# A change to a kernel

A Trainium2 kernel in raw Bass. Each change is traced through the code before it is run; then its result is given, and at the end why.

## The inputs

From the reference program:

~~~python
kernel_name = 'mk_perceiver_d1_seqx_r8_0c5f5b'
~~~

The reference program's inputs, by name, type and shape:

~~~text
x: float32 [4, 32, 256]
ctx_512: float32 [4, 512, 64]
L0_xattn_Wq: float32 [256, 256]
L0_xattn_Wkv_expand: float32 [512, 64]
L0_xattn_Wout: float32 [256, 256]
L0_attn_Wq: float32 [256, 256]
L0_attn_bq: float32 [256]
L0_attn_Bq: float32 [16, 256]
L0_attn_Aq: float32 [256, 16]
L0_attn_Wk: float32 [256, 256]
L0_attn_bk: float32 [256]
L0_attn_Bk: float32 [16, 256]
L0_attn_Ak: float32 [256, 16]
L0_attn_Wv: float32 [256, 256]
L0_attn_bv: float32 [256]
L0_attn_Bv: float32 [16, 256]
L0_attn_Av: float32 [256, 16]
L0_attn_Wo: float32 [256, 256]
L0_attn_bo: float32 [256]
L0_attn_Bo: float32 [16, 256]
L0_attn_Ao: float32 [256, 16]
L0_ffn_router_w: float32 [32, 256]
L0_ffn_expert_bias: float32 [32]
L0_ffn_gate_w: float32 [32, 128, 256]
L0_ffn_up_w: float32 [32, 128, 256]
L0_ffn_down_w: float32 [32, 256, 128]
L0_ffn_shared_gate_w: float32 [128, 256]
L0_ffn_shared_up_w: float32 [128, 256]
L0_ffn_shared_down_w: float32 [256, 128]
~~~

## The kernel

This version passes the check below. Parts that the changes do not touch are left out, as marked.

~~~python
from contextlib import ExitStack
import concourse.bass as bass
from concourse import mybir
F32 = mybir.dt.float32
BF16 = mybir.dt.bfloat16
F32R = mybir.dt.float32r
ALU = mybir.AluOpType
ACT = mybir.ActivationFunctionType
AX_X = mybir.AxisListType.X
B, S, D, L = 4, 32, 256, 64
T = B * S
DC = D // 128
NH, HD = 16, 16
G = 4
NG = NH // G
V1 = HD + 1
R = 16
LORA_SCALE = 8.0 / R
SM_SCALE = HD ** -0.5
E, I, K = 32, 128, 4
CLIP = 7.0
WARM = (8, 0, 1, 1, 1, 1, 2, 1, 9, 1, 1, 0, 0, 0, 3, 1, 9, 1)
EPS = 1e-5
PAIRS = E // 2
GU = 4 * I
PAIR = DC * GU + 2 * D
RING = 4
RAW = 8
HI_LO = ((0, 0), (0, 1), (1, 0))
SENTINEL = 3e38
TINY = 1e-30
IDENT, HMASK, BIASQ, BIASK, BIASV, EBIAS, ROUTER = 0, 128, 132, 134, 136, 138, 170
SMALL = ROUTER + DC * E
CTX, WKV = 0, T
ONES, BO = 0, T
def build(nc, x, small, causal, ctx_kv, x_wq, x_wo, lora, rows, attn_w, shared_w, moe_w, out):
    with ExitStack() as ctx:
        def sb(name, shape, dt=F32):
            return ctx.enter_context(nc.sbuf_tensor(name, shape, dt))
        def pb(name):
            return ctx.enter_context(nc.psum_tensor(name, [128, 512], F32))
        def sem(name):
            return ctx.enter_context(nc.semaphore(name))
        x_sb = sb("x_sb", [T, D])
        small_sb = sb("small_sb", [128, SMALL])
        causal_sb = sb("causal_sb", [128, 128 + 2 * G * S], BF16)
        ctx_sb = sb("ctx_sb", [L, T + 2 * D])
        xwq_sb = sb("xwq_sb", [128, DC, D])
        xwo_sb = sb("xwo_sb", [128, DC, D])
        lora_sb = sb("lora_sb", [R, 2, 4, D])
        rows_sb = sb("rows_sb", [1, T + D])
        aw_sb = sb("aw_sb", [128, 4, DC * D])
        shared_sb = sb("shared_sb", [128, DC * 2 * I + D])
        gu_raw = sb("gu_raw", [128, RAW * DC * GU])
        gu_w = sb("gu_w", [128, RING, 2, DC * GU], F32R)
        dn_w = sb("dn_w", [128, PAIRS * 2 * D])
        ident = small_sb[:, IDENT:IDENT + 128]
        hmask = small_sb[:, HMASK:HMASK + G]
        stats = sb("stats", [T, 3, 6])
        moments = sb("moments", [T, 3, 2])
# ... lines 61 to 65 left out
        xnT = sb("xnT", [128, 3, DC, T])
        qT = sb("qT", [128, 2, DC, T])
# ... lines 68 to 76 left out
        x1 = sb("x1", [T, D])
        warm_sb = sb("warm_sb", [128, 512], BF16)
        x2 = sb("x2", [T, D])
# ... lines 80 to 98 left out
        gu_clip = sb("gu_clip", [T, 4, 2, 2, I])
# ... lines 100 to 104 left out
        bK, bV, bT, bQ, bS0, bS1, bO, bY = (pb(n) for n in ("bK", "bV", "bT", "bQ", "bS0", "bS1", "bO", "bY"))
# ... lines 106 to 108 left out
        bGU = (bT, bS0, bS1, bY)
        ld = {n: sem("ld_" + n) for n in ("x", "small", "causal", "ctx", "xwq", "xwo", "lora", "rows",
                                          "aw", "shared")}
# ... lines 112 to 127 left out
        v_psum = sem("v_psum")
        q_psum = sem("q_psum")
        k_ready = sem("k_ready")
        v_ready = sem("v_ready")
        q_ready = sem("q_ready")
        lora_psum = sem("lora_psum")
        lora_merged = sem("lora_merged")
# ... lines 135 to 146 left out
        x_ready = sem("x_ready")
# ... lines 148 to 161 left out
        xnT_parts_ready = sem("xnT_parts_ready")
# ... lines 163 to 169 left out
        def _(sp):
            for name, dst, src in (("x", x_sb, x), ("small", small_sb, small), ("causal", causal_sb, causal),
                                   ("lora", lora_sb, lora), ("aw", aw_sb, attn_w), ("xwo", xwo_sb, x_wo),
                                   ("rows", rows_sb, rows), ("shared", shared_sb, shared_w)):
                sp.dma_start(dst[:], src).then_inc(ld[name], 16)
            def load_gu(p, slot, j, before):
                if before is not None:
                    sp.wait_ge(ld_gu[j], before * 16)
                nc.sync.dma_start(gu_raw[:, bass.ds(slot * (DC * GU), DC * GU)], moe_w[:, bass.ds(p * PAIR, DC * GU)]
                                  ).then_inc(ld_gu[j], 16)
            def load_dn(p, j, before):
                if before is not None:
                    sp.wait_ge(ld_dn[j], before * 16)
                nc.sync.dma_start(dn_w[:, bass.ds(p * (2 * D), 2 * D)], moe_w[:, bass.ds(p * PAIR + DC * GU, 2 * D)]
                                  ).then_inc(ld_dn[j], 16)
            for p in range(RAW):
                load_gu(p, p, p % 2, p // 2 or None)
            for p in range(2):
                load_dn(p, p, None)
            with nc.sync.Fori(1, RAW // 2) as i:
                for u in range(2):
                    load_dn(i * 2 + u, u, i)
            with nc.sync.Fori(0, (PAIRS - RAW) // 2) as i:
                for u in range(2):
                    for c in range(DC):
                        sp.wait_ge(gu_lo_ready[c], i * 2 + (u + 1))
                    load_gu(i * 2 + (RAW + u), i * 2 + u, u, i + RAW // 2)
                    load_dn(i * 2 + (RAW + u), u, i + RAW // 2)
            sp.wait_ge(fin, 1)
            sp.dma_start(out, y_sb[:]).then_inc(stored, 16)
            sp.wait_ge(stored, 16)
        @block.gpsimd
        def _(pool):
            nc.gpsimd.memset(inv_sqrt_power[:], -0.5).then_inc(powers_set, 1)
            nc.gpsimd.memset(ln_floor[:], 2.0 ** -64).then_inc(powers_set, 1)
            nc.gpsimd.memset(v_heads[:], 0.0).then_inc(zeroed, 1)
            nc.gpsimd.memset(key[:, E:E + K], SENTINEL).then_inc(zeroed, 1)
            pool.wait_ge(zeroed, 2)
            for j in range(G):
                nc.gpsimd.memset(v_heads[j * S:(j + 1) * S, :, :, :, j, HD], 1.0).then_inc(zeroed, 1)
            pool.wait_ge(zeroed, 2 + G)
            pool.wait_ge(powers_set, 2)
            def inverse_sqrt(n):
                pool.wait_ge(var_ready, n + 1)
                nc.gpsimd.tensor_tensor(rstd[:, n:n + 1], var_eps[:, n:n + 1], inv_sqrt_power[:], ALU.pow
                                        ).then_inc(rstd_ready, 1)
            inverse_sqrt(0)
            def gu_low(p, slot, raw, c):
                pool.wait_ge(gu_hi_ready, p + 1)
                nc.gpsimd.tensor_tensor(gu_w[:, slot, 1, c * GU:(c + 1) * GU],
                                        gu_raw[:, bass.ds(raw * (DC * GU) + c * GU, GU)],
                                        gu_w[:, slot, 0, c * GU:(c + 1) * GU], ALU.subtract
                                        ).then_inc(gu_lo_ready[c], 1)
            for p in range(RING):
                if p == 2:
                    inverse_sqrt(1)
                for c in range(DC):
                    gu_low(p, p, p, c)
            inverse_sqrt(2)
            for p in range(RING, RAW):
                gu_low(p, p % RING, p, 0)
            with nc.gpsimd.Fori(0, (PAIRS - RAW) // RING) as i:
                for u in range(RING):
                    gu_low(i * RING + (RAW + u), u, i * RING + u, 0)
        @block.tensor
        def _(pe):
            def merge_lora(m, bank):
                for c in range(DC):
                    last = nc.tensor.matmul(bank[:, c * D:(c + 1) * D], lora_sb[:, 0, m, c * 128:(c + 1) * 128],
                                            lora_sb[:, 1, m, :], start=True, stop=True)
                last.then_inc(lora_psum, 1)
            def transpose_xn(n):
                pe.wait_ge(xn_ready, n + 1)
                for c in range(DC):
                    last = nc.tensor.transpose(bT[:, c * T:(c + 1) * T], xn[:, n, c * 128:(c + 1) * 128], ident)
                last.then_inc(xnT_psum, 1)
            def project_T(banks, side, w, a, done):
                for c in range(DC):
                    for k in range(DC):
                        last = nc.tensor.matmul(banks[c][:, side * c * T:(side * c + 1) * T],
                                                w[:, k, c * 128:(c + 1) * 128], xnT[:, a, k, :],
                                                start=(k == 0), stop=(k == DC - 1))
                    if c == DC - 1 or not side:
                        last.then_inc(done, 1)
            def keep_warm(bank, n):
                for _ in range(n):
                    nc.tensor.matmul(bank[:, :], warm_sb[:, 0:128], warm_sb[:, :], start=True, stop=True)
            def values(a, x_t, w, chunks):
                for b in range(B):
                    for k in range(chunks):
                        for j in range(G):
                            last = nc.tensor.matmul(
                                bV[j * S:(j + 1) * S, b * NG * HD:(b + 1) * NG * HD],
                                x_t(k)[:, b * S:(b + 1) * S],
                                w(k).rearrange("p (n j d) -> p n j d", j=G, d=HD)[:, :, j, :],
                                start=(k == 0), stop=(k == chunks - 1), skip_group_check=True)
                last.then_inc(v_psum, 1)
            def scores(a, g):
                r = slice(64 * g, 64 * g + 64)
                if a == 0:
                    nc.tensor.matmul(bS[g][:, 0:2 * G * S], causal_sb[:, 0:128], causal_sb[:, 128:],
                                     start=True, stop=False, skip_group_check=True)
                for c in range(DC):
                    for b in range(B):
                        last = nc.tensor.matmul(bS[g][b * S:(b + 1) * S, c * G * S:(c + 1) * G * S],
                                                qT[r, a, c, b * S:(b + 1) * S],
                                                k_heads[r, a, c, :, b * S:(b + 1) * S],
                                                start=(a == 1), stop=True, skip_group_check=True)
                last.then_inc(scores_ready, 1)
            def transpose_probs(a, g):
                pe.wait_ge(exp_ready, 2 * a + g + 1)
                for c in range(DC):
                    last = nc.tensor.transpose((bT, bK)[g][:, c * T:(c + 1) * T],
                                               probs[:, g, c * G * S:(c + 1) * G * S], ident)
                last.then_inc(probsT_psum, 1)
            def attend(a, g):
                pe.wait_ge(probsT_ready, 2 * a + g + 1)
                for c in range(DC):
                    n = 2 * c + g
                    for b in range(B):
                        last = nc.tensor.matmul(bO[b * S:(b + 1) * S, n * G * V1:(n + 1) * G * V1],
                                                probsT[:, g, c, b * S:(b + 1) * S], v_heads[:, a, b, n],
                                                start=True, stop=True, skip_group_check=True)
                last.then_inc(pv_ready, 1)
            def project_out(a, w):
                pe.wait_ge(heads_ready, a + 1)
                for c in range(DC):
                    last = nc.tensor.transpose(bT[:, c * T:(c + 1) * T], heads_out[:, a, c * 128:(c + 1) * 128], ident)
                last.then_inc(headsT_psum, 1)
                keep_warm(bS0, WARM[7 + 8 * a])
                pe.wait_ge(headsT_ready, a + 1)
                for c in range(DC):
                    last = nc.tensor.matmul(bY[:, 0:D], heads_outT[:, a, c, :], w[:, c, :],
                                            start=(a == 0 and c == 0), stop=(c == DC - 1))
                last.then_inc(y_psum, 1)
            pe.wait_ge(warm_set, 1)
            keep_warm(bS0, WARM[0])
            pe.wait_ge(ld["ctx"], 16)
            for c in range(DC):
                nc.tensor.matmul(bKK[c][:, 0:T], ctx_sb[:, WKV + c * 128:WKV + (c + 1) * 128],
                                 ctx_sb[:, CTX:CTX + T], start=True, stop=True).then_inc(k_psum, 1)
            pe.wait_ge(ld["small"], 16)
            keep_warm(bS0, WARM[1])
            transpose_xn(0)
            values(0, lambda k: ctx_sb[:, CTX:CTX + T], lambda k: ctx_sb[:, WKV + D:WKV + 2 * D], 1)
            keep_warm(bS0, WARM[2])
            pe.wait_ge(ld["xwq"], 16)
            pe.wait_ge(xnT_ready, 1)
            project_T((bQ, bQ), 1, xwq_sb, 0, q_psum)
            keep_warm(bO, WARM[3])
            pe.wait_ge(ld["causal"], 16)
            pe.wait_ge(q_ready, 1)
            pe.wait_ge(k_ready, 2)
            scores(0, 0)
            scores(0, 1)
            pe.wait_ge(ld["lora"], 16)
            merge_lora(0, bY)
            keep_warm(bO, WARM[4])
            transpose_probs(0, 0)
            transpose_probs(0, 1)
            merge_lora(1, bQ)
            keep_warm(bS0, WARM[5])
            pe.wait_ge(v_ready, 2)
            attend(0, 0)
            attend(0, 1)
            merge_lora(2, bV)
            keep_warm(bS0, WARM[6])
            pe.wait_ge(ld["xwo"], 16)
            pe.wait_ge(lora_merged, 1)
            project_out(0, xwo_sb)
            merge_lora(3, bO)
            keep_warm(bS0, WARM[8])
            transpose_xn(1)
            keep_warm(bS0, WARM[9])
            pe.wait_ge(xnT_ready, 2)
            aw = [aw_sb[:, m].rearrange("p (c n) -> p c n", c=DC) for m in range(4)]
            pe.wait_ge(lora_merged, 1)
            project_T(bKK, 0, aw[0], 1, k_psum)
            pe.wait_ge(lora_merged, 2)
            project_T((bQ, bQ), 1, aw[1], 1, q_psum)
            keep_warm(bS1, WARM[10])
            pe.wait_ge(q_ready, 2)
            pe.wait_ge(k_ready, 4)
            scores(1, 0)
            scores(1, 1)
            pe.wait_ge(lora_merged, 3)
            values(1, lambda k: xnT[:, 1, k, :], lambda k: aw[2][:, k, :], DC)
            keep_warm(bO, WARM[12])
            transpose_probs(1, 0)
            pe.wait_ge(ld["rows"], 16)
            nc.tensor.matmul(bY[:, 0:D], rows_sb[:, ONES:ONES + T], rows_sb[:, BO:BO + D], start=True, stop=False)
            transpose_probs(1, 1)
            pe.wait_ge(lora_merged, 4)
            for c in range(DC):
                nc.tensor.matmul(bY[:, 0:D], small_sb[:, BIASV + c:BIASV + c + 1].to_broadcast([128, T]),
                                 aw[3][:, c, :], start=False, stop=False)
            keep_warm(bS0, WARM[13])
            pe.wait_ge(v_ready, 4)
            attend(1, 0)
            attend(1, 1)
            keep_warm(bS0, WARM[14])
            project_out(1, aw[3])
            keep_warm(bS0, WARM[16])
            transpose_xn(2)
            keep_warm(bS0, WARM[17])
            pe.wait_ge(xnT_ready, 3)
            for k in range(DC):
                last = nc.tensor.matmul(bQ[:, 0:E], xnT[:, 2, k, :], small_sb[:, ROUTER + k * E:ROUTER + (k + 1) * E],
                                        start=(k == 0), stop=(k == DC - 1))
            last.then_inc(logits_ready, 1)
            def gate_up(n, j):
                if not (isinstance(n, int) and n <= 3):
                    pe.wait_ge(clip_ready, n - 3)
                for k in range(DC):
                    pe.wait_ge(gu_lo_ready[k], n)
                    for a, w in HI_LO:
                        last = nc.tensor.matmul(bGU[j][:, 0:GU], xnT_parts[:, a, k, :],
                                                gu_w[:, (j - 1) % RING, w, k * GU:(k + 1) * GU],
                                                start=(k == 0 and a == w == 0), stop=(k == DC - 1 and a == 1))
                last.then_inc(gu_ready, 1)
            def transpose_h(n, j, width=2):
                pe.wait_ge(h_ready, n + 1)
                for e in range(width):
                    last = nc.tensor.transpose(bH[j % 2][:, e * T:(e + 1) * T], h[:, j % 2, e, :], ident)
                last.then_inc(hT_psum, 1)
            def down(n, j, visit, stop=False):
                pe.wait_ge(ld_dn[(j + 1) % 2], visit * 16)
                pe.wait_ge(hT_ready, n + 1)
                for e in range(2):
                    last = nc.tensor.matmul(bO[:, 0:D], hT[:, j % 2, e, :],
                                            dn_w[:, bass.ds((n - 1) * (2 * D) + e * D, D)],
                                            start=False, stop=(stop and e == 1), skip_group_check=True)
                last.then_inc(y_done, 1)
            pe.wait_ge(ld["shared"], 16)
            pe.wait_ge(xnT_parts_ready, 1)
            for k in range(DC):
                last = nc.tensor.matmul(bGU[0][:, 0:2 * I], xnT[:, 2, k, :], shared_sb[:, k * 2 * I:(k + 1) * 2 * I],
                                        start=(k == 0), stop=(k == DC - 1))
            last.then_inc(gu_ready, 1)
            for n in range(1, 6):
                gate_up(n, n % 4)
            transpose_h(0, 0, width=1)
            transpose_h(1, 1)
            gate_up(6, 2)
            pe.wait_ge(hT_ready, 1)
            nc.tensor.matmul(bO[:, 0:D], hT[:, 0, 0, :], shared_sb[:, DC * 2 * I:], start=True, stop=False,
                             skip_group_check=True).then_inc(y_done, 1)
            down(1, 1, 1)
            transpose_h(2, 2)
            with nc.tensor.Fori(0, (PAIRS - RAW) // 4) as i:
                for u in range(3, 7):
                    gate_up(i * 4 + (u + 4), u % 4)
                    down(i * 4 + (u - 1), (u - 1) % 4, i * 2 + u // 2)
                    transpose_h(i * 4 + u, u % 4)
            for n in range(PAIRS - 5, PAIRS + 1):
                if n + 4 <= PAIRS:
                    gate_up(n + 4, n % 4)
                down(n - 1, (n - 1) % 4, n // 2)
                transpose_h(n, n % 4)
            down(PAIRS, 0, PAIRS // 2, stop=True)
        @block.scalar
        def _(act):
            act.dma_start(ctx_sb[:], ctx_kv).then_inc(ld["ctx"], 16)
            act.dma_start(xwq_sb[:], x_wq).then_inc(ld["xwq"], 16)
            nc.scalar.preload_act_table_set("natural_log_exp_and_others")
            def exp_half(a, g):
                act.wait_ge(shift_ready, 2 * a + g + 1)
                nc.scalar.activation(probs[:, g], shifted[:, g], ACT.Exp, scale=SM_SCALE).then_inc(exp_ready, 1)
            def copy_xnT(n):
                act.wait_ge(xnT_psum, n + 1)
                nc.scalar.activation(xnT[:, n], bT[:, 0:DC * T], ACT.Copy).then_inc(xnT_ready, 1)
            def copy_v(a, heads):
                act.wait_ge(v_psum, a + 1)
                for j in heads:
                    r = slice(j * S, (j + 1) * S)
                    last = nc.scalar.activation(v_heads[r, a, :, :, j, 0:HD],
                                                bV[r, 0:D].rearrange("p (b n d) -> p b n d", b=B, d=HD), ACT.Copy)
                return last
            def gu_high(p, slot, raw, visit):
                act.wait_ge(ld_gu[slot % 2], visit * 16)
                if not (isinstance(p, int) and p < RING):
                    act.wait_ge(gu_ready, p - 2)
                nc.scalar.activation(gu_w[:, slot, 0], gu_raw[:, bass.ds(raw * (DC * GU), DC * GU)], ACT.Copy
                                     ).then_inc(gu_hi_ready, 1)
            def copy_headsT(a):
                act.wait_ge(headsT_psum, a + 1)
                nc.scalar.activation(heads_outT[:, a], bT[:, 0:DC * T], ACT.Copy).then_inc(headsT_ready, 1)
            act.wait_ge(zeroed, 2 + G)
            copy_xnT(0)
            copy_v(0, (0,))
            act.wait_ge(q_psum, 1)
            nc.scalar.activation(qT[:, 0], bQ[:, 0:DC * T], ACT.Copy).then_inc(q_ready, 1)
            copy_v(0, (1, 2)).then_inc(v_ready, 1)
            exp_half(0, 0)
            exp_half(0, 1)
            for p in range(2):
                gu_high(p, p, p, 1)
            copy_headsT(0)
            for p in range(2, RING):
                gu_high(p, p, p, 2)
            copy_xnT(1)
            act.wait_ge(q_psum, 2)
            for c in range(DC):
                last = nc.scalar.activation(qT[:, 1, c], bQ[:, c * T:(c + 1) * T], ACT.Identity,
                                            bias=small_sb[:, BIASQ + c:BIASQ + c + 1])
            last.then_inc(q_ready, 1)
            exp_half(1, 0)
            copy_v(1, (0,))
            exp_half(1, 1)
            copy_v(1, (1, 2)).then_inc(v_ready, 1)
            copy_headsT(1)
            copy_xnT(2)
            nc.scalar.activation(xnT_parts[:, 0], bT[:, 0:DC * T], ACT.Copy).then_inc(xnT_hi_ready, 1)
            act.wait_ge(logits_ready, 1)
            nc.scalar.activation(abs_logits[:], bQ[:, 0:E], ACT.Abs).then_inc(abs_ready, 1)
            act.wait_ge(abs_ready, 1)
            nc.scalar.activation(e_abs[:], abs_logits[:], ACT.Exp, scale=-1.0).then_inc(e_abs_ready, 1)
            act.wait_ge(one_plus_ready, 1)
            nc.scalar.activation(ln_one_plus[:], one_plus[:], ACT.Ln).then_inc(ln_ready, 1)
            act.wait_ge(softplus_ready, 1)
            act.wait_ge(powers_set, 2)
            nc.scalar.activation(ln_softplus[:], softplus[:], ACT.Ln, bias=ln_floor[:]
                                 ).then_inc(ln_softplus_ready, 1)
            act.wait_ge(half_power_ready, 1)
            nc.scalar.activation(root[:], half_power[:], ACT.Exp, scale=0.5).then_inc(root_ready, 1)
            nc.scalar.preload_act_table(ACT.Silu)
            def silu_unit(n, j, width=2):
                act.wait_ge(clip_ready, n + 1)
                nc.scalar.activation(silu[:, j % 2, 0:width], gu_clip[:, j, 0:width, 0, :], ACT.Silu
                                     ).then_inc(silu_ready, 1)
            def hT_unit(n, j, width=2):
                act.wait_ge(hT_psum, n + 1)
                nc.scalar.activation(hT[:, j, 0:width], bH[j][:, 0:width * T], ACT.Copy).then_inc(hT_ready, 1)
            silu_unit(0, 0, width=1)
            gu_high(4, 0, 4, 3)
            silu_unit(1, 1)
            gu_high(5, 1, 5, 3)
            hT_unit(0, 0, width=1)
            for n in (1, 2):
                silu_unit(n + 1, (n + 1) % 4)
                gu_high(n + 5, (n + 5) % RING, n + 5, (n + 5) // 2 + 1)
                hT_unit(n, n % 2)
            with nc.scalar.Fori(0, (PAIRS - RAW) // RING) as i:
                for u in range(RING):
                    silu_unit(i * RING + (4 + u), u)
                    gu_high(i * RING + (RAW + u), u, i * RING + u, i * (RING // 2) + (RAW + u) // 2 + 1)
# ... lines 516 to 521 left out
        def _(dve):
            links = {"ln": 0, "route": 0}
            def link(ins, which, s):
                links[which] += 1
                ins.then_inc(s, 1)
                dve.wait_ge(s, links[which])
            def layer_norm(n, src):
                link(nc.vector.bn_stats(stats[:, n], src), "ln", ln_step)
                link(nc.vector.bn_aggr(moments[:, n], stats[:, n]), "ln", ln_step)
                nc.vector.tensor_scalar(var_eps[:, n:n + 1], moments[:, n, 1:2], EPS, None, ALU.add
                                        ).then_inc(var_ready, 1)
                if n == 0:
                    dve.wait_ge(ld["small"], 16)
                dve.wait_ge(rstd_ready, n + 1)
                nc.vector.tensor_scalar(xn[:, n], src, moments[:, n, 0:1], rstd[:, n:n + 1],
                                        ALU.subtract, ALU.mult).then_inc(xn_ready, 1)
            def spread_keys(a, c):
                dve.wait_ge(k_psum, DC * a + c + 1)
                src = bKK[c][:, 0:T].unsqueeze(1).to_broadcast([128, G, T])
                mask = hmask.unsqueeze(2).to_broadcast([128, G, T])
                if a == 0:
                    ins = nc.vector.tensor_tensor(k_heads[:, a, c], src, mask, ALU.mult)
                else:
                    ins = nc.vector.scalar_tensor_tensor(k_heads[:, a, c], src, small_sb[:, BIASK + c:BIASK + c + 1],
                                                         mask, ALU.add, ALU.mult)
                ins.then_inc(k_ready, 1)
            def shift_half(a, g):
                dve.wait_ge(scores_ready, 2 * a + g + 1)
                sc = bS[g][:, 0:2 * G * S].rearrange("p (h k) -> p h k", k=S)
                nc.vector.tensor_reduce(row_max[:, a, g], sc, AX_X, ALU.max).then_inc(max_ready, 1)
                dve.wait_ge(max_ready, 2 * a + g + 1)
                nc.vector.tensor_tensor(shifted[:, g].rearrange("p (h k) -> p h k", k=S), sc,
                                        row_max[:, a, g].unsqueeze(2).to_broadcast([T, 2 * G, S]), ALU.subtract
                                        ).then_inc(shift_ready, 1)
            def copy_probsT(a, g):
                dve.wait_ge(probsT_psum, 2 * a + g + 1)
                nc.vector.tensor_copy(probsT[:, g], (bT, bK)[g][:, 0:DC * T]).then_inc(probsT_ready, 1)
            def copy_v(a):
                dve.wait_ge(v_psum, a + 1)
                dve.wait_ge(zeroed, 2 + G)
                j = G - 1
                r = slice(j * S, (j + 1) * S)
                nc.vector.tensor_copy(v_heads[r, a, :, :, j, 0:HD],
                                      bV[r, 0:D].rearrange("p (b n d) -> p b n d", b=B, d=HD)).then_inc(v_ready, 1)
            def merge_lora(m, bank):
                dve.wait_ge(lora_psum, m + 1)
                nc.vector.scalar_tensor_tensor(aw_sb[:, m], bank[:, :], LORA_SCALE, aw_sb[:, m],
                                               ALU.mult, ALU.add).then_inc(lora_merged, 1)
            def attention_tail(a, src, dst):
                dve.wait_ge(pv_ready, 2 * (a + 1))
                o = bO[:, 0:NH * V1].rearrange("p (h d) -> p h d", h=NH)
                nc.vector.reciprocal(inv_sum[:, a], o[:, :, HD]).then_inc(inv_ready, 1)
                dve.wait_ge(inv_ready, a + 1)
                nc.vector.tensor_tensor(heads_out[:, a].rearrange("p (h d) -> p h d", h=NH), o[:, :, 0:HD],
                                        inv_sum[:, a].unsqueeze(2).to_broadcast([T, NH, HD]), ALU.mult
                                        ).then_inc(heads_ready, 1)
                if a == 0:
                    merge_lora(1, bQ)
                    merge_lora(2, bV)
                dve.wait_ge(y_psum, a + 1)
                nc.vector.tensor_tensor(dst, bY[:, 0:D], src, ALU.add).then_inc(x_ready, 1)
                dve.wait_ge(x_ready, a + 1)
            nc.vector.memset(warm_sb[:], 1.0).then_inc(warm_set, 1)
            dve.wait_ge(ld["x"], 16)
            layer_norm(0, x_sb[:])
            for c in range(DC):
                spread_keys(0, c)
            for a in range(2):
                if a == 1:
                    layer_norm(1, x1[:])
                    merge_lora(3, bO)
                    for c in range(DC):
                        spread_keys(1, c)
                shift_half(a, 0)
                shift_half(a, 1)
                copy_v(a)
                copy_probsT(a, 0)
                copy_probsT(a, 1)
                if a == 0:
                    dve.wait_ge(ld["aw"], 16)
                    merge_lora(0, bY)
                attention_tail(a, (x_sb[:], x1[:])[a], (x1[:], x2[:])[a])
            layer_norm(2, x2[:])
            dve.wait_ge(xnT_hi_ready, 1)
            nc.vector.tensor_tensor(xnT_parts[:, 1], bT[:, 0:DC * T], xnT_parts[:, 0], ALU.subtract
                                    ).then_inc(xnT_parts_ready, 1)
            def clip(n, j, width=2):
                dve.wait_ge(gu_ready, n + 1)
                if not (isinstance(n, int) and n < 4):
                    dve.wait_ge(h_ready, n - 3)
                nc.vector.tensor_scalar(gu_clip[:, j, 0:width], bGU[j][:, 0:width * 2 * I], CLIP, -CLIP,
                                        ALU.min, ALU.max).then_inc(clip_ready, 1)
            def step(ins):
                link(ins, "route", route_step)
            logits = bQ[:, 0:E]
            dve.wait_ge(e_abs_ready, 1)
            nc.vector.tensor_scalar(one_plus[:], e_abs[:], 1.0, None, ALU.add).then_inc(one_plus_ready, 1)
            dve.wait_ge(one_plus_ready, 1)
            step(nc.vector.tensor_scalar(den[:], one_plus[:], -1.0, TINY, ALU.add, ALU.add))
            step(nc.vector.reciprocal(den[:], den[:]))
            step(nc.vector.tensor_tensor(den[:], den[:], e_abs[:], ALU.mult))
            dve.wait_ge(ln_ready, 1)
            step(nc.vector.scalar_tensor_tensor(ratio[:], ln_one_plus[:], TINY, den[:], ALU.add, ALU.mult))
            nc.vector.scalar_tensor_tensor(softplus[:], logits, 0.0, ratio[:], ALU.max, ALU.add
                                           ).then_inc(softplus_ready, 1)
            dve.wait_ge(ln_softplus_ready, 1)
            nc.vector.scalar_tensor_tensor(half_power[:], logits, -100.0, ln_softplus[:], ALU.max, ALU.min
                                           ).then_inc(half_power_ready, 1)
            clip(0, 0, width=1)
            dve.wait_ge(root_ready, 1)
            step(nc.vector.reciprocal(inv_root[:], root[:]))
            step(nc.vector.tensor_tensor(inv_root[:], inv_root[:], softplus[:], ALU.mult))
            step(nc.vector.tensor_tensor(score2[:], inv_root[:], root[:], ALU.add))
            dve.wait_ge(zeroed, 2)
            step(nc.vector.scalar_tensor_tensor(key[:, 0:E], score2[:], 0.5, small_sb[:, EBIAS:EBIAS + E],
                                                ALU.mult, ALU.add))
            clip(1, 1)
            step(nc.vector.max(top8[:], key[:, 0:E]))
            step(nc.vector.memset(top8[:, K:8], SENTINEL))
            step(nc.vector.match_replace(replaced[:], top8[:], key[:], -SENTINEL))
            step(nc.vector.tensor_tensor(chosen[:], replaced[:, 0:E], key[:, 0:E], ALU.not_equal))
            step(nc.vector.scalar_tensor_tensor(weight[:], chosen[:], 0.5, score2[:], ALU.mult, ALU.mult,
                                                accum_out=weight_sum[:, 0:1]))
            step(nc.vector.tensor_scalar(weight_sum[:, 1:2], weight_sum[:, 0:1], 1e-20, None, ALU.add))
            step(nc.vector.reciprocal(weight_sum[:, 0:1], weight_sum[:, 1:2]))
            nc.vector.tensor_scalar(gate[:], weight[:], weight_sum[:, 0:1], None, ALU.mult).then_inc(gate_ready, 1)
            def gu_low(p, slot, raw):
                dve.wait_ge(gu_hi_ready, p + 1)
                nc.vector.tensor_tensor(gu_w[:, slot, 1, GU:], gu_raw[:, bass.ds(raw * (DC * GU) + GU, GU)],
                                        gu_w[:, slot, 0, GU:], ALU.subtract).then_inc(gu_lo_ready[1], 1)
            def gate_h(n, j):
                dve.wait_ge(silu_ready, n + 1)
                if not (isinstance(n, int) and n < 2):
                    dve.wait_ge(hT_psum, n - 1)
                for e in range(2):
                    last = nc.vector.scalar_tensor_tensor(h[:, j % 2, e], gu_clip[:, j, e, 1, :],
                                                          gate[:, bass.ds((n - 1) * 2 + e, 1)], silu[:, j % 2, e],
                                                          ALU.mult, ALU.mult)
                last.then_inc(h_ready, 1)
            dve.wait_ge(silu_ready, 1)
            nc.vector.tensor_tensor(h[:, 0, 0], gu_clip[:, 0, 0, 1, :], silu[:, 0, 0], ALU.mult).then_inc(h_ready, 1)
            dve.wait_ge(gate_ready, 1)
            gu_low(4, 0, 4)
            for n in range(1, 4):
                clip(n + 1, (n + 1) % 4)
                gu_low(n + 4, n % RING, n + 4)
                gate_h(n, n % 4)
            with nc.vector.Fori(0, (PAIRS - RAW) // RING) as i:
# ... lines 670 to 677 left out
            dve.wait_ge(y_done, PAIRS + 1)
            nc.vector.tensor_tensor(y_sb[:], bO[:, 0:D], x2[:], ALU.add).then_inc(fin, 1)
def kernel(**inputs):
    import ml_dtypes
# ... lines 682 to 685 left out
    def chunked(w):
        return w.T.reshape(DC, 128, w.shape[0]).transpose(1, 0, 2)
    small = np.zeros((128, SMALL), np.float32)
# ... lines 689 to 698 left out
    causal[:, 128:] = np.tile(np.where(hidden, -1e30, 0.0), (1, 2 * G))
# ... lines 700 to 716 left out
    args = {n: nc.dram_tensor(n + "_dram", a.shape, mybir.dt.from_np(a.dtype), kind="ExternalInput").ap()
            for n, a in arrays.items()}
    out = nc.dram_tensor("out_dram", (T, D), F32, kind="ExternalOutput").ap()
# ... lines 720 to 723 left out
~~~

## The check

Each version is built for the chip and then run in the instruction-level simulator with its race detector on. The run must end, and the outputs must be finite and agree with the reference within bounds. A version can fail by a data race, a semaphore race, a deadlock, NaN or inf, wrong values, a read of memory that it has not written, or a refusal by the build. The simulator fills memory that was never written with NaN and refuses most reads of bytes that still belong to an earlier tile.

## Change 1, to the kernel above

~~~diff
--- before.py
+++ after.py
@@ -19,7 +19,7 @@
 SM_SCALE = HD ** -0.5
 E, I, K = 32, 128, 4
 CLIP = 7.0
-WARM = (8, 0, 1, 1, 1, 1, 2, 1, 9, 1, 1, 0, 0, 0, 3, 1, 9, 1)
+WARM = (8, 2, 0, 1, 0, 0, 6, 1, 0, 0, 8, 1, 1, 1)
 EPS = 1e-5
 PAIRS = E // 2
 GU = 4 * I
@@ -221,7 +221,7 @@
                                         gu_w[:, slot, 0, c * GU:(c + 1) * GU], ALU.subtract
                                         ).then_inc(gu_lo_ready[c], 1)
             for p in range(RING):
-                if p == 2:
+                if p == 1:
                     inverse_sqrt(1)
                 for c in range(DC):
                     gu_low(p, p, p, c)
@@ -249,13 +249,12 @@
                         last = nc.tensor.matmul(banks[c][:, side * c * T:(side * c + 1) * T],
                                                 w[:, k, c * 128:(c + 1) * 128], xnT[:, a, k, :],
                                                 start=(k == 0), stop=(k == DC - 1))
-                    if c == DC - 1 or not side:
-                        last.then_inc(done, 1)
+                    last.then_inc(done, 1)
             def keep_warm(bank, n):
                 for _ in range(n):
                     nc.tensor.matmul(bank[:, :], warm_sb[:, 0:128], warm_sb[:, :], start=True, stop=True)
-            def values(a, x_t, w, chunks):
-                for b in range(B):
+            def values(a, x_t, w, chunks, batches):
+                for b in batches:
                     for k in range(chunks):
                         for j in range(G):
                             last = nc.tensor.matmul(
@@ -291,87 +290,89 @@
                                                 probsT[:, g, c, b * S:(b + 1) * S], v_heads[:, a, b, n],
                                                 start=True, stop=True, skip_group_check=True)
                 last.then_inc(pv_ready, 1)
+            def residual(a, src):
+                nc.tensor.matmul(bY[:, 0:D], ident, src, start=True, stop=False)
             def project_out(a, w):
                 pe.wait_ge(heads_ready, a + 1)
                 for c in range(DC):
                     last = nc.tensor.transpose(bT[:, c * T:(c + 1) * T], heads_out[:, a, c * 128:(c + 1) * 128], ident)
                 last.then_inc(headsT_psum, 1)
-                keep_warm(bS0, WARM[7 + 8 * a])
+                keep_warm(bS0, WARM[11 + a])
                 pe.wait_ge(headsT_ready, a + 1)
                 for c in range(DC):
                     last = nc.tensor.matmul(bY[:, 0:D], heads_outT[:, a, c, :], w[:, c, :],
-                                            start=(a == 0 and c == 0), stop=(c == DC - 1))
+                                            start=False, stop=(c == DC - 1))
                 last.then_inc(y_psum, 1)
             pe.wait_ge(warm_set, 1)
             keep_warm(bS0, WARM[0])
+            pe.wait_ge(ld["small"], 16)
+            transpose_xn(0)
             pe.wait_ge(ld["ctx"], 16)
             for c in range(DC):
                 nc.tensor.matmul(bKK[c][:, 0:T], ctx_sb[:, WKV + c * 128:WKV + (c + 1) * 128],
                                  ctx_sb[:, CTX:CTX + T], start=True, stop=True).then_inc(k_psum, 1)
-            pe.wait_ge(ld["small"], 16)
             keep_warm(bS0, WARM[1])
-            transpose_xn(0)
-            values(0, lambda k: ctx_sb[:, CTX:CTX + T], lambda k: ctx_sb[:, WKV + D:WKV + 2 * D], 1)
-            keep_warm(bS0, WARM[2])
             pe.wait_ge(ld["xwq"], 16)
             pe.wait_ge(xnT_ready, 1)
             project_T((bQ, bQ), 1, xwq_sb, 0, q_psum)
-            keep_warm(bO, WARM[3])
+            values(0, lambda k: ctx_sb[:, CTX:CTX + T], lambda k: ctx_sb[:, WKV + D:WKV + 2 * D], 1, range(B))
+            keep_warm(bO, WARM[2])
             pe.wait_ge(ld["causal"], 16)
             pe.wait_ge(q_ready, 1)
             pe.wait_ge(k_ready, 2)
             scores(0, 0)
             scores(0, 1)
             pe.wait_ge(ld["lora"], 16)
-            merge_lora(0, bY)
-            keep_warm(bO, WARM[4])
+            merge_lora(0, bQ)
+            pe.wait_ge(ld["x"], 16)
+            residual(0, x_sb[:])
+            keep_warm(bO, WARM[3])
             transpose_probs(0, 0)
             transpose_probs(0, 1)
-            merge_lora(1, bQ)
-            keep_warm(bS0, WARM[5])
+            keep_warm(bS0, WARM[4])
             pe.wait_ge(v_ready, 2)
             attend(0, 0)
             attend(0, 1)
-            merge_lora(2, bV)
-            keep_warm(bS0, WARM[6])
+            merge_lora(1, bV)
+            pe.wait_ge(lora_merged, 1)
+            merge_lora(2, bQ)
+            keep_warm(bS0, WARM[5])
             pe.wait_ge(ld["xwo"], 16)
-            pe.wait_ge(lora_merged, 1)
             project_out(0, xwo_sb)
             merge_lora(3, bO)
-            keep_warm(bS0, WARM[8])
+            keep_warm(bS0, WARM[6])
             transpose_xn(1)
-            keep_warm(bS0, WARM[9])
+            keep_warm(bS0, WARM[7])
             pe.wait_ge(xnT_ready, 2)
             aw = [aw_sb[:, m].rearrange("p (c n) -> p c n", c=DC) for m in range(4)]
-            pe.wait_ge(lora_merged, 1)
+            pe.wait_ge(x_ready, 1)
             project_T(bKK, 0, aw[0], 1, k_psum)
-            pe.wait_ge(lora_merged, 2)
-            project_T((bQ, bQ), 1, aw[1], 1, q_psum)
-            keep_warm(bS1, WARM[10])
-            pe.wait_ge(q_ready, 2)
+            pe.wait_ge(lora_merged, 3)
+            project_T((bQ, bS1), 0, aw[1], 1, q_psum)
+            values(1, lambda k: xnT[:, 1, k, :], lambda k: aw[2][:, k, :], DC, range(B // 2))
+            pe.wait_ge(q_ready, 3)
             pe.wait_ge(k_ready, 4)
             scores(1, 0)
             scores(1, 1)
-            pe.wait_ge(lora_merged, 3)
-            values(1, lambda k: xnT[:, 1, k, :], lambda k: aw[2][:, k, :], DC)
-            keep_warm(bO, WARM[12])
+            values(1, lambda k: xnT[:, 1, k, :], lambda k: aw[2][:, k, :], DC, range(B // 2, B))
+            keep_warm(bQ, WARM[8])
             transpose_probs(1, 0)
+            residual(1, x1[:])
+            transpose_probs(1, 1)
+            pe.wait_ge(v_ready, 4)
+            pe.wait_ge(lora_merged, 4)
+            attend(1, 0)
+            attend(1, 1)
             pe.wait_ge(ld["rows"], 16)
-            nc.tensor.matmul(bY[:, 0:D], rows_sb[:, ONES:ONES + T], rows_sb[:, BO:BO + D], start=True, stop=False)
-            transpose_probs(1, 1)
-            pe.wait_ge(lora_merged, 4)
+            nc.tensor.matmul(bY[:, 0:D], rows_sb[:, ONES:ONES + T], rows_sb[:, BO:BO + D], start=False, stop=False)
             for c in range(DC):
                 nc.tensor.matmul(bY[:, 0:D], small_sb[:, BIASV + c:BIASV + c + 1].to_broadcast([128, T]),
                                  aw[3][:, c, :], start=False, stop=False)
+            keep_warm(bS0, WARM[9])
+            project_out(1, aw[3])
+            keep_warm(bS0, WARM[10])
+            transpose_xn(2)
             keep_warm(bS0, WARM[13])
-            pe.wait_ge(v_ready, 4)
-            attend(1, 0)
-            attend(1, 1)
-            keep_warm(bS0, WARM[14])
-            project_out(1, aw[3])
-            keep_warm(bS0, WARM[16])
-            transpose_xn(2)
-            keep_warm(bS0, WARM[17])
             pe.wait_ge(xnT_ready, 3)
             for k in range(DC):
                 last = nc.tensor.matmul(bQ[:, 0:E], xnT[:, 2, k, :], small_sb[:, ROUTER + k * E:ROUTER + (k + 1) * E],
@@ -401,11 +402,11 @@
                                             start=False, stop=(stop and e == 1), skip_group_check=True)
                 last.then_inc(y_done, 1)
             pe.wait_ge(ld["shared"], 16)
-            pe.wait_ge(xnT_parts_ready, 1)
             for k in range(DC):
-                last = nc.tensor.matmul(bGU[0][:, 0:2 * I], xnT[:, 2, k, :], shared_sb[:, k * 2 * I:(k + 1) * 2 * I],
+                last = nc.tensor.matmul(bV[:, 0:2 * I], xnT[:, 2, k, :], shared_sb[:, k * 2 * I:(k + 1) * 2 * I],
                                         start=(k == 0), stop=(k == DC - 1))
             last.then_inc(gu_ready, 1)
+            pe.wait_ge(xnT_parts_ready, 1)
             for n in range(1, 6):
                 gate_up(n, n % 4)
             transpose_h(0, 0, width=1)
@@ -414,18 +415,18 @@
             pe.wait_ge(hT_ready, 1)
             nc.tensor.matmul(bO[:, 0:D], hT[:, 0, 0, :], shared_sb[:, DC * 2 * I:], start=True, stop=False,
                              skip_group_check=True).then_inc(y_done, 1)
+            transpose_h(2, 2)
             down(1, 1, 1)
-            transpose_h(2, 2)
             with nc.tensor.Fori(0, (PAIRS - RAW) // 4) as i:
                 for u in range(3, 7):
                     gate_up(i * 4 + (u + 4), u % 4)
+                    transpose_h(i * 4 + u, u % 4)
                     down(i * 4 + (u - 1), (u - 1) % 4, i * 2 + u // 2)
-                    transpose_h(i * 4 + u, u % 4)
             for n in range(PAIRS - 5, PAIRS + 1):
                 if n + 4 <= PAIRS:
                     gate_up(n + 4, n % 4)
+                transpose_h(n, n % 4)
                 down(n - 1, (n - 1) % 4, n // 2)
-                transpose_h(n, n % 4)
             down(PAIRS, 0, PAIRS // 2, stop=True)
         @block.scalar
         def _(act):
@@ -439,7 +440,7 @@
                 act.wait_ge(xnT_psum, n + 1)
                 nc.scalar.activation(xnT[:, n], bT[:, 0:DC * T], ACT.Copy).then_inc(xnT_ready, 1)
             def copy_v(a, heads):
-                act.wait_ge(v_psum, a + 1)
+                act.wait_ge(v_psum, 1 + 2 * a)
                 for j in heads:
                     r = slice(j * S, (j + 1) * S)
                     last = nc.scalar.activation(v_heads[r, a, :, :, j, 0:HD],
@@ -456,23 +457,22 @@
                 nc.scalar.activation(heads_outT[:, a], bT[:, 0:DC * T], ACT.Copy).then_inc(headsT_ready, 1)
             act.wait_ge(zeroed, 2 + G)
             copy_xnT(0)
-            copy_v(0, (0,))
-            act.wait_ge(q_psum, 1)
+            for c in range(DC):
+                act.wait_ge(q_psum, c + 1)
             nc.scalar.activation(qT[:, 0], bQ[:, 0:DC * T], ACT.Copy).then_inc(q_ready, 1)
-            copy_v(0, (1, 2)).then_inc(v_ready, 1)
+            copy_v(0, (0, 1, 2)).then_inc(v_ready, 1)
             exp_half(0, 0)
             exp_half(0, 1)
-            for p in range(2):
-                gu_high(p, p, p, 1)
+            gu_high(0, 0, 0, 1)
             copy_headsT(0)
-            for p in range(2, RING):
-                gu_high(p, p, p, 2)
+            gu_high(1, 1, 1, 1)
+            gu_high(2, 2, 2, 2)
             copy_xnT(1)
-            act.wait_ge(q_psum, 2)
+            gu_high(3, 3, 3, 2)
             for c in range(DC):
-                last = nc.scalar.activation(qT[:, 1, c], bQ[:, c * T:(c + 1) * T], ACT.Identity,
-                                            bias=small_sb[:, BIASQ + c:BIASQ + c + 1])
-            last.then_inc(q_ready, 1)
+                act.wait_ge(q_psum, DC + c + 1)
+                nc.scalar.activation(qT[:, 1, c], (bQ, bS1)[c][:, 0:T], ACT.Identity,
+                                     bias=small_sb[:, BIASQ + c:BIASQ + c + 1]).then_inc(q_ready, 1)
             exp_half(1, 0)
             copy_v(1, (0,))
             exp_half(1, 1)
@@ -557,7 +557,7 @@
                 dve.wait_ge(probsT_psum, 2 * a + g + 1)
                 nc.vector.tensor_copy(probsT[:, g], (bT, bK)[g][:, 0:DC * T]).then_inc(probsT_ready, 1)
             def copy_v(a):
-                dve.wait_ge(v_psum, a + 1)
+                dve.wait_ge(v_psum, 1 + 2 * a)
                 dve.wait_ge(zeroed, 2 + G)
                 j = G - 1
                 r = slice(j * S, (j + 1) * S)
@@ -567,7 +567,7 @@
                 dve.wait_ge(lora_psum, m + 1)
                 nc.vector.scalar_tensor_tensor(aw_sb[:, m], bank[:, :], LORA_SCALE, aw_sb[:, m],
                                                ALU.mult, ALU.add).then_inc(lora_merged, 1)
-            def attention_tail(a, src, dst):
+            def attention_tail(a, dst):
                 dve.wait_ge(pv_ready, 2 * (a + 1))
                 o = bO[:, 0:NH * V1].rearrange("p (h d) -> p h d", h=NH)
                 nc.vector.reciprocal(inv_sum[:, a], o[:, :, HD]).then_inc(inv_ready, 1)
@@ -576,11 +576,11 @@
                                         inv_sum[:, a].unsqueeze(2).to_broadcast([T, NH, HD]), ALU.mult
                                         ).then_inc(heads_ready, 1)
                 if a == 0:
-                    merge_lora(1, bQ)
-                    merge_lora(2, bV)
+                    merge_lora(1, bV)
+                    merge_lora(2, bQ)
                 dve.wait_ge(y_psum, a + 1)
-                nc.vector.tensor_tensor(dst, bY[:, 0:D], src, ALU.add).then_inc(x_ready, 1)
-                dve.wait_ge(x_ready, a + 1)
+                layer_norm(a + 1, bY[:, 0:D])
+                nc.vector.tensor_copy(dst, bY[:, 0:D]).then_inc(x_ready, 1)
             nc.vector.memset(warm_sb[:], 1.0).then_inc(warm_set, 1)
             dve.wait_ge(ld["x"], 16)
             layer_norm(0, x_sb[:])
@@ -588,7 +588,6 @@
                 spread_keys(0, c)
             for a in range(2):
                 if a == 1:
-                    layer_norm(1, x1[:])
                     merge_lora(3, bO)
                     for c in range(DC):
                         spread_keys(1, c)
@@ -599,17 +598,16 @@
                 copy_probsT(a, 1)
                 if a == 0:
                     dve.wait_ge(ld["aw"], 16)
-                    merge_lora(0, bY)
-                attention_tail(a, (x_sb[:], x1[:])[a], (x1[:], x2[:])[a])
-            layer_norm(2, x2[:])
+                    merge_lora(0, bQ)
+                attention_tail(a, (x1[:], x2[:])[a])
             dve.wait_ge(xnT_hi_ready, 1)
             nc.vector.tensor_tensor(xnT_parts[:, 1], bT[:, 0:DC * T], xnT_parts[:, 0], ALU.subtract
                                     ).then_inc(xnT_parts_ready, 1)
-            def clip(n, j, width=2):
+            def clip(n, j, width=2, bank=None):
                 dve.wait_ge(gu_ready, n + 1)
                 if not (isinstance(n, int) and n < 4):
                     dve.wait_ge(h_ready, n - 3)
-                nc.vector.tensor_scalar(gu_clip[:, j, 0:width], bGU[j][:, 0:width * 2 * I], CLIP, -CLIP,
+                nc.vector.tensor_scalar(gu_clip[:, j, 0:width], (bank or bGU[j])[:, 0:width * 2 * I], CLIP, -CLIP,
                                         ALU.min, ALU.max).then_inc(clip_ready, 1)
             def step(ins):
                 link(ins, "route", route_step)
@@ -627,7 +625,7 @@
             dve.wait_ge(ln_softplus_ready, 1)
             nc.vector.scalar_tensor_tensor(half_power[:], logits, -100.0, ln_softplus[:], ALU.max, ALU.min
                                            ).then_inc(half_power_ready, 1)
-            clip(0, 0, width=1)
+            clip(0, 0, width=1, bank=bV)
             dve.wait_ge(root_ready, 1)
             step(nc.vector.reciprocal(inv_root[:], root[:]))
             step(nc.vector.tensor_tensor(inv_root[:], inv_root[:], softplus[:], ALU.mult))
~~~

### Trace

1. Hunks, in order.
- `WARM` becomes 14 entries, indices 0 to 13.
- Pool: `inverse_sqrt(1)` moves from p == 2 to p == 1.
- `project_T` increments `done` for every c; `values` takes `batches`.
- New `residual` (bY, `start=True`); `project_out` always uses `start=False`.
- PE front: `transpose_xn(0)` precedes the keys, and `values(0)` follows the q projection. LoRA banks become bQ, bV, bQ, bO. The second q goes to (bQ, bS1), and `values(1)` is halved.
- The shared expert's product moves to bV, before `xnT_parts_ready`. `transpose_h(n)` moves before `down(n-1)`.
- ACT: new `q_psum`/`v_psum` counts, `gu_high` order, q copies per bank.
- DVE: `layer_norm(a + 1, bY[:, 0:D])`, x1/x2 by `tensor_copy`, no `x_ready` wait, `clip(0)` from bV.

2. WARM. Indices used are 0 to 10, 11 + a, and 13, all in range. Non-zero fills: bS0 (0, 1, 6, 7, 10, 11, 12, 13) and bO (3, one matmul). The bO fill precedes `attend(0, 0)`, when bO holds nothing to be read. The bS0 fills at 6 onward follow PE's `exp_ready` waits, which follow the shift that read bS0. Index 11 is inside `project_out(0)`, also after exp; index 12 follows `exp_ready` 4. Index 1 precedes `scores(0, 0)`. None hits live data.

3. Semaphore counts. `project_T` for a=0 raises `q_psum` to 1 and 2; ACT waits for both before `qT[:, 0]`. For a=1 it reaches 3 and 4, and ACT waits `DC + c + 1` = 3, 4. `q_ready` goes 1, then 2, 3; PE waits 1, then 3. `k_psum` still gets 3 and 4 at a=1, since the old condition also fired per c when `side` was 0. `v_psum`: 1 from `values(0)`, then 2 and 3 from the halves; both readers wait `1 + 2 * a` = 1, 3. `v_ready`: ACT 1 plus DVE 1 gives 2, later 4. Counts agree everywhere.

4. Which banks are bKK? Its definition is left out. In the passing code, keys were written and then, before any `k_ready` wait, bT, bV, bQ, bO (WARM[3] = 1) and bS0 (WARM[2] = 1) were overwritten, and at a=1 bS1 (WARM[10] = 1). Only bK and bY remain, so bKK must lie within bK and bY.

5. Does bY survive its new role? `residual(0, x_sb[:])` comes after `pe.wait_ge(k_ready, 2)`, so the first keys are read; x and ident are covered by `ld["x"]` and `ld["small"]`. It clears the bits with `start=True` and writes; nothing else writes bY until `project_out(0)`, whose `start=False` adds. `merge_lora(0)` has left bY for bQ. DVE then reads bY in `layer_norm(1)` and the x1 copy, which raises `x_ready`. PE's next bY write is `project_T(bKK, ...)`, after `pe.wait_ge(x_ready, 1)`. Keys in bY are read before `k_ready` 4, which PE waits for before `scores(1, 0)`; `residual(1, x1[:])` is later, starts fresh, and reads x1 after `x_ready` 1. Rows, bias and output products add. The sum is the same x + y as before.

6. Operands of `residual`: lhsT is the fp32 [128, 128] identity, rhs fp32 [128, 256], output 256 fp32 columns within one bank. Identity is symmetric, so the product is src. `bn_stats` and `tensor_scalar` reading one PSUM tensor are legal for VectorE by the Trainium skill's PSUM page; the copy to SBUF likewise.

7. LoRA banks. `merge_lora(0, bQ)`: ACT's read of bQ ended at `q_ready` 1, which PE waited for. `merge_lora(1, bV)`: both V copies ended by `v_ready` 2. `merge_lora(2, bQ)`: guarded by `lora_merged` 1. DVE merges 0 from bQ, 1 from bV, 2 from bQ, 3 from bO, matching PE order. `merge_lora(3, bO)` follows `heads_ready` 1, and `attend(1, 0)` follows `lora_merged` 4. `project_T((bQ, bS1), ...)` and `values(1)` follow `lora_merged` 3. bQ, bV and aw[0..2] are then free and merged.

8. bS1 as a q bank: its earlier reader `shift_half(0, 1)` is before `exp_ready` 2, waited in `transpose_probs(0, 1)`. `scores(1, 1)` overwrites it after `q_ready` 3, so ACT's read is over. Halved `values(1)`: each (b, j) finishes its k=0, 1 pair in its quadrant before the next b starts there; a later `start=True` clears bits, not data.

9. Cycle at the first attention? ACT takes `copy_xnT(0)`, then q, then V; PE produces xnT, q, V in that order. Pool takes `gu_low(0)`, needing ACT's `gu_high(0)`, which precedes `copy_headsT(0)`. `inverse_sqrt(1)` then needs `var_ready` 2, from bY after `y_psum` 1, needing only `headsT_ready` 1. Then rstd, xn, `transpose_xn(1)`, `copy_xnT(1)`; before that ACT's `gu_high(1)` and `gu_high(2)` need only loads. `gu_low(3)` gets `gu_high(3)`, after `copy_xnT(1)`, before `inverse_sqrt(2)`. The chain runs forward.

10. Removed `x_ready` wait: who orders the x2 copy against the last add? The copy precedes `xnT_parts[:, 1]` on VectorE, whose increment PE awaits before `gate_up(1)`; PE's `y_done` comes back to DVE before `y_sb`. The skill's VectorE page warns that a direct same-engine read-after-write is unsafe, but many instructions and this semaphore chain lie between. The same increment covers `gate_up(3)` overwriting bY. No same-engine read of x1 remains on DVE.

11. Shared expert in bV: V copies ended at `v_ready` 4, xnT[:, 2] is ready at `xnT_ready` 3. `clip(0, ..., bank=bV)` awaits `gu_ready` 1. If bH (left out) includes bV, its first write awaits `h_ready` 1, which follows `clip(0)`. bT is first rewritten by `gate_up(4, 0)`, after `xnT_parts_ready`. `bank or bGU[j]` assumes a tensor handle is truthy; nothing printed suggests otherwise.

12. The swapped tail. Does `transpose_h(n)` overwrite bH[n % 2] unread? Its last reader is `hT_unit(n-2)`. PE now issues `down(n-2)` before `transpose_h(n)`, with `hT_ready` at least n-1, meaning unit n-2 is done. n=2: `hT_ready` 1 was awaited before the shared down product. n=3: `down(1)` awaited 2. n=7 (second trip): `down(5)` awaited 6. n=16: `down(14)` awaited 15.

13. Does `hT_unit(n)`, awaiting only `hT_psum` n+1, overwrite hT[n % 2] while `down(n-2)` reads it? The TensorE page states that matmuls start and complete in program order, and `transpose_h(n)` follows `down(n-2)`, so its increment shows that read ended. For n=2 the reader is the shared down product, also earlier. Two buffers are exactly enough.

14. Cycle in the tail? `transpose_h(n)` needs `gate_h(n)`, which needs `hT_psum` n-1, already issued. `down(n-1)` needs `hT_unit(n-1)`, whose `hT_psum` n came earlier. Only the final add waits on `y_done`. `down(PAIRS, ..., stop=True)` remains last.

15. Weighing: every count matches and each moved bank has an ordered release. The riskiest new access is `hT_unit(n)` against `down(n-2)`, closed by PE's in-order completion with `down(n-2)` before `transpose_h(n)`. Next is bY as residual accumulator, closed by `pe.wait_ge(x_ready, 1)`. Residual doubt lies in unprinted definitions (bKK, bH) and the x2 chain. The forecast is a pass.

Verdict before the run: it passes the check (chance of passing: 86 in 100).

### Result

The version passed the check.

## Why change 1 passed

A near version failed with a data race:

~~~text
PsumBankConflict: PSUM bank conflict (core 0): Activation READ(bQ) and the earlier PE WRITE(bQ) both use PSUM bank 3, partitions 0-31, and nothing orders them: the earlier instruction is PE instruction #104 and engine Activation is only synchronized with PE instructions through #102.
Prior Instruction I-420 :  PE Matmult out=[dt.float32@bQ_set+128:[[512, 128], [1, 128]]] in=[dt.float32@xnT_set+384:[[768, 128], [1, 128]], dt.float32@aw_sb_set+896:[[2048, 128], [1, 128]]] start_tensor_calc=False stop_tensor_calc=True tile_size=(128, 128) tile_position=(0, 0)  update:S[q_psum]++1
[cut]
~~~

From that version to this one:

~~~diff
--- before.py
+++ after.py
@@ -349,5 +349,5 @@
             project_T(bKK, 0, aw[0], 1, k_psum)
             pe.wait_ge(lora_merged, 3)
-            project_T((bQ, bQ), 1, aw[1], 1, q_psum)
+            project_T((bQ, bS1), 0, aw[1], 1, q_psum)
             values(1, lambda k: xnT[:, 1, k, :], lambda k: aw[2][:, k, :], DC, range(B // 2))
             pe.wait_ge(q_ready, 3)
@@ -472,5 +472,5 @@
             for c in range(DC):
                 act.wait_ge(q_psum, DC + c + 1)
-                nc.scalar.activation(qT[:, 1, c], bQ[:, c * T:(c + 1) * T], ACT.Identity,
+                nc.scalar.activation(qT[:, 1, c], (bQ, bS1)[c][:, 0:T], ACT.Identity,
                                      bias=small_sb[:, BIASQ + c:BIASQ + c + 1]).then_inc(q_ready, 1)
             exp_half(1, 0)
~~~

The place that could most easily break is the second q projection. `project_T` now runs `last.then_inc(done, 1)` after every chunk, and ACT reads chunk c=0 once `q_psum` is 3, while PE may still write chunk c=1.

In the near version both chunks were in bQ. The message names the pair: PE #104, writing `bQ_set+128` from `aw_sb_set+896` (m=1, k=1, c=1), against an Activation read of bQ, with ACT synchronised only through #102, the last matmul of c=0. The columns need not overlap: the Trainium skill's PSUM page says two engines collide on one bank and 32-partition quadrant, disjoint columns included.

Here `project_T((bQ, bS1), 0, aw[1], 1, q_psum)` puts c=1 in another bank, and ACT reads `(bQ, bS1)[c][:, 0:T]`. bS1 is free: its last reader is `shift_half(0, 1)`, behind `exp_ready` 2, which PE awaits in `transpose_probs(0, 1)`; `scores(1, 1)` rewrites it only after `q_ready` 3.

At a=0 both chunks stay in bQ, but ACT waits in the loop `act.wait_ge(q_psum, c + 1)` for both before its single read. In the passing kernel, `if c == DC - 1 or not side` gave one increment after both chunks.

The trace in hindsight. Step 8 came nearest to deciding it: it shows bS1 free before the projection and kept until `q_ready` 3. Step 3 has the right counts, `q_psum` 3 and 4. Neither says that an increment per chunk lets ACT read bQ while PE still writes the other chunk, so the reason for the second bank was missed; step 13 was called the riskiest place instead. Step 4's bKK is an inference, since its definition is left out, as is bH in step 11. The pass settles, for the simulator, the truth of `bank or bGU[j]` and the doubts on bKK, bH and the x2 chain; on a chip these are not run.

To carry over. When a producer's single increment is split into one per chunk so that another engine can start early, check that no two chunks share a PSUM bank and 32-partition quadrant, because disjoint columns of one bank and quadrant still collide.
